# A change to a kernel

A Trainium2 kernel in Tile for eight cores. Each change is traced through the code before it is run; then its result is given, and at the end why.

## The inputs

From the reference program:

~~~python
kernel_name = 'mk_adaln_d1_jaxref_r2_014875'
~~~

The reference program's inputs, by name, type and shape, before any split over the cores:

~~~text
L0_attn_x: bfloat16 [8, 1024, 512]
L0_attn_ln_w: bfloat16 [2, 512]
L0_attn_ln_b: bfloat16 [2, 512]
L0_attn_in_proj_w: bfloat16 [2, 2192, 512]
L0_attn_conv_w: bfloat16 [2, 1152, 4]
L0_attn_conv_b: bfloat16 [2, 1152]
L0_attn_dt_bias: bfloat16 [2, 16]
L0_attn_A_log: bfloat16 [2, 16]
L0_attn_D: bfloat16 [2, 16]
L0_attn_rms_w: bfloat16 [2, 1024]
L0_attn_out_proj_w: bfloat16 [2, 512, 1024]
L0_ffn_W_r: bfloat16 [512, 512]
L0_ffn_W_k: bfloat16 [512, 512]
L0_ffn_W_v: bfloat16 [512, 512]
L0_ffn_mu_r: bfloat16 [512]
L0_ffn_mu_k: bfloat16 [512]
L0_c: bfloat16 [8, 512]
L0_wmod: bfloat16 [512, 3072]
~~~

## The kernel

This version passes the check below.

~~~python
import concourse.bass as bass
import concourse.tile as tile
from concourse import mybir
from concourse.masks import make_identity, make_upper_triangular
from concourse.kernels.custom_comms.mesh import tile_mesh_allgather_device
F32 = mybir.dt.float32
I32 = mybir.dt.int32
BF = mybir.dt.bfloat16
ACT = mybir.ActivationFunctionType
OP = mybir.AluOpType
D = 512
DI = 1024
NH = 16
HD = 64
DP = 2192
L = 1024
L_CH = L // 128
EPS = 1e-5
LN2 = 0.6931471805599453
GROUPS = [list(range(8))]
def input_shard_spec():
    b = ("core_a", "core_b", "hbm")
    return {"L0_attn_x": (b, None, None), "L0_c": (b, None)}
def kernel(tc, ins, outs):
    nc = tc.nc
    out = outs[0]
    x_in = ins["L0_attn_x"]
    v, s, g, t = nc.vector, nc.scalar, nc.gpsimd, nc.tensor
    with (
        tc.sbuf_pool(name="const", bufs=1) as const,
        tc.sbuf_pool(name="work", bufs=2) as work,
        tc.sbuf_pool(name="small", bufs=2) as small,
        tc.psum_pool(name="psum", bufs=2) as psum,
        tc.tile_pool(name="dram", bufs=3, space=bass.MemoryType.DRAM) as dram,
    ):
        PS_BUFS = {"p0": 2, "p1": 2, "h0": 1, "h1": 1, "f": 2}
        def P(tag, shape=(128, 512), dt=F32):
            return psum.tile(list(shape), dt, name=f"ps_{tag}", bufs=PS_BUFS[tag])
        def W(name, shape, dt=BF, bufs=2):
            return work.tile(list(shape), dt, name=name, bufs=bufs)
        def G2(l, shape, dt=BF):
            return work.tile(list(shape), dt, name=f"g2_{l}", bufs=5)
        def TH(l):
            return work.tile([128, 512], BF, name=f"th{l}", bufs=2)
        cr4 = W("sz0", [4, 128])
        nc.sync.dma_start(out=cr4[:], in_=ins["L0_c"][:, :].rearrange("o (k p) -> (o k) p", p=128))
        wm_view = ins["L0_wmod"][:, :].rearrange("(k p) n -> p k n", p=128)
        def load_wmod(i):
            res = []
            for q in range(2):
                w = G2(1, [128, 2, 512])
                nc.sync.dma_start(out=w[:], in_=wm_view[:, 2 * q:2 * q + 2, i * 512:(i + 1) * 512])
                res += [w[:, 0, :], w[:, 1, :]]
            return res
        def load_x(c, name="xt"):
            xt = W(name, [128, D])
            nc.sync.dma_start(out=xt[:], in_=x_in[0, c * 128:(c + 1) * 128, :])
            return xt
        wm_pre = {1: load_wmod(1)}
        x_pre = {0: load_x(0)}
        wm_pre[0] = load_wmod(0)
        winT, woT = [], []
        for l in range(2):
            winT.append(const.tile([128, 4, DP], BF, name=f"winT{l}"))
            woT.append(const.tile([128, 8, D], BF, name=f"woT{l}"))
        wf = {n: const.tile([128, 4, D], BF, name=f"w{n}T") for n in "rkv"}
        vrow = W("sz1", [40, 128], bufs=1)
        rows = ((0, ins["L0_attn_ln_w"][:, :].rearrange("l (k p) -> (l k) p", p=128)),
                (8, ins["L0_attn_ln_b"][:, :].rearrange("l (k p) -> (l k) p", p=128)),
                (16, ins["L0_attn_rms_w"][:, :].rearrange("l (k p) -> (l k) p", p=128)),
                (32, ins["L0_ffn_mu_r"][:].rearrange("(k p) -> k p", p=128)),
                (36, ins["L0_ffn_mu_k"][:].rearrange("(k p) -> k p", p=128)))
        for r0, ap in rows:
            nc.scalar.dma_start(out=vrow[r0:r0 + ap.shape[0]], in_=ap)
        rb = const.tile([128, 3, 2, NH], BF, name="rb")
        for i, n in enumerate(("dt_bias", "A_log", "D")):
            nc.gpsimd.dma_start(out=rb[:, i], in_=ins[f"L0_attn_{n}"][:, :].unsqueeze(0).to_broadcast([128, 2, NH]))
        wrow = W("sz0", [18, 512])
        nc.scalar.dma_start(out=wrow[:], in_=ins["L0_attn_conv_w"][:, :, :].rearrange("l (f p) q -> (l f) (p q)", p=128))
        for a, b in ((2176, 2192), (1024, 1600), (1600, 2176), (0, 1024)):
            nc.sync.dma_start_transpose(out=winT[0][:, :, a:b], in_=ins["L0_attn_in_proj_w"][0, a:b, :])
        nc.sync.dma_start_transpose(out=woT[0][:], in_=ins["L0_attn_out_proj_w"][0])
        def late_weights():
            for a, b in ((1024, 2192), (0, 1024)):
                nc.sync.dma_start_transpose(out=winT[1][:, :, a:b], in_=ins["L0_attn_in_proj_w"][1, a:b, :])
            nc.sync.dma_start_transpose(out=woT[1][:], in_=ins["L0_attn_out_proj_w"][1])
            for n in "krv":
                nc.sync.dma_start_transpose(out=wf[n][:], in_=ins[f"L0_ffn_W_{n}"][:, :])
        crow = const.tile([128, 1152], BF, name="crow")
        v.memset(crow[:], 0.0)
        for l in range(2):
            nc.gpsimd.dma_start(out=crow[32 * l:32 * l + 1], in_=ins["L0_attn_conv_b"][l].unsqueeze(0))
        ident = const.tile([128, 128], BF, name="ident")
        make_identity(nc, ident[:])
        mhalf = const.tile([128, 1], F32, name="mhalf")
        v.memset(mhalf[:], -0.5)
        pc0 = P("p0", (128, 4), BF)
        t.transpose(pc0[:], cr4[:], ident[0:4, 0:4])
        cf = small.tile([128, 4], F32, name="cf", bufs=1)
        th0 = small.tile([128, 4], F32, name="cth", bufs=1)
        s.activation(th0[:], pc0[:], ACT.Tanh, scale=0.5)
        v.tensor_scalar(out=cf[:], in0=pc0[:], scalar1=0.5, scalar2=None, op0=OP.mult)
        csf = const.tile([128, 4], F32, name="csf")
        v.scalar_tensor_tensor(out=csf[:], in0=th0[:], scalar=1.0, in1=cf[:], op0=OP.add, op1=OP.mult)
        cs = const.tile([128, 3, 4], BF, name="cs")
        for i in range(3):
            v.tensor_copy(out=cs[:, i], in_=csf[:])
            if i < 2:
                v.tensor_tensor(out=csf[:], in0=csf[:], in1=cs[:, i], op=OP.subtract)
        def make_csb(parts=3):
            res = []
            for i in range(parts):
                pb = TH(i % 2) if i < 2 else W("thf", [128, 512], bufs=1)
                v.tensor_copy(out=pb[:].rearrange("p (k m) -> p k m", k=4), in_=cs[:, i].unsqueeze(2).to_broadcast([128, 4, 128]))
                res.append(pb)
            return res
        csb = make_csb(1)
        def mod_row(i, csb, parts=3):
            w = wm_pre.pop(i, None) or load_wmod(i)
            ps = P("p1")
            for q in range(parts):
                for k in range(4):
                    t.matmul(ps[:], csb[q][:, 128 * k:128 * k + 128], w[k], start=q + k == 0, stop=q + k == parts + 2)
            return ps
        ca1 = const.tile([128, D], BF, name="ca1")
        v.tensor_scalar(out=ca1[:], in0=mod_row(1, csb, 1)[:], scalar1=1.0, scalar2=None, op0=OP.add)
        sa = const.tile([128, D], BF, name="sa")
        s.copy(out=sa[:], in_=mod_row(0, csb, 1)[:])
        pv0 = P("p0", (128, 40), BF)
        t.transpose(pv0[:], vrow[:], ident[0:40, 0:40])
        vcol = const.tile([128, 40], F32, name="vcol")
        v.tensor_copy(out=vcol[:], in_=pv0[:])
        lnw = [vcol[:, 0:4], vcol[:, 4:8]]
        lnb = [vcol[:, 8:12], vcol[:, 12:16]]
        rmsw = [vcol[:, 16:24], vcol[:, 24:32]]
        mur, muk = vcol[:, 32:36], vcol[:, 36:40]
        dtb, negA, diag = [], [], []
        for l in range(2):
            dtb.append(rb[:, 0, l])
            na = const.tile([128, NH], F32, name=f"negA{l}")
            s.activation(na[:], rb[:, 1, l], ACT.Exp)
            v.tensor_scalar(out=na[:], in0=na[:], scalar1=-1.0, scalar2=None, op0=OP.mult)
            negA.append(na)
        U = const.tile([128, 128], BF, name="U")
        make_upper_triangular(nc, U[:], 1.0, True)
        ones = const.tile([128, 128], BF, name="ones")
        g.memset(ones[:], 1.0)
        Lt, Rt, C0t, C1t, Btt, Pt, Ft = {}, {}, {}, {}, {}, {}, {}
        for i, key in enumerate(((0, 0), (0, 1), (1, 0), (1, 1))):
            lt = const.tile([99, 2, 128], BF, name=f"Lt{i}")
            if i == 0:
                g.memset(lt[:], 0.0)
                for q in range(2):
                    sl = lt[0:96, q, 64 * q:64 * q + 64]
                    g.affine_select(out=sl, in_=sl, compare_op=OP.is_ge, fill=-1e9, base=-32,
                                    pattern=[[-1, 64]], channel_multiplier=1)
                g.memset(lt[0:32], 0.0)
                g.memset(lt[96:99], 1.0)
                for q, fill in enumerate((0.0, -1e9)):
                    sl = lt[96:99, :, 64 * q:64 * q + 64]
                    g.affine_select(out=sl, in_=sl, compare_op=OP.is_ge, fill=fill, base=1,
                                    pattern=[[0, 2], [0, 64]], channel_multiplier=-1)
            else:
                v.tensor_copy(out=lt[:], in_=Lt[0, 0][:])
            Lt[key] = lt
            c0 = const.tile([128, 128], BF, name=f"C0{i}")
            c1 = const.tile([128, 128], BF, name=f"C1{i}")
            v.memset(c0[64:128], 0.0)
            v.memset(c1[0:64], 0.0)
            C0t[key], C1t[key] = c0, c1
            Ft[key] = const.tile([96, 128], BF, name=f"Ft{i}")
            pt = const.tile([128, 4, 32], BF, name=f"Pt{i}")
            v.memset(pt[:], 0.0)
            Pt[key] = pt
        for i in range(2):
            rt = const.tile([99, NH, 128], BF, name=f"Rt{i}")
            if i == 0:
                v.memset(rt[:], 0.0)
                r2 = rt[0:96].rearrange("p h (q t) -> p (h q) t", q=2)
                g.affine_select(out=r2, in_=r2, compare_op=OP.not_equal, fill=1.0, base=-32,
                                pattern=[[0, 2 * NH], [-1, 64]], channel_multiplier=1)
                for p0 in (0, -16):
                    g.affine_select(out=rt[0:32], in_=rt[0:32], compare_op=OP.not_equal, fill=-1.0, base=p0,
                                    pattern=[[-1, NH], [0, 128]], channel_multiplier=1)
                v.memset(rt[96:99, :, 0:64], 1.0)
            else:
                v.tensor_copy(out=rt[:], in_=Rt[0][:])
            Rt[i] = rt
            bt = const.tile([128, 192], BF, name=f"Bt{i}")
            v.memset(bt[:], 0.0)
            Btt[i] = bt
        hot = []
        for l in range(2):
            o = const.tile([128, 128], BF, name=f"hot{l}")
            v.memset(o[:], 0.0)
            v.memset(o[32 * l:32 * l + 1], 1.0)
            hot.append(o)
        pw0 = P("p0", (128, 4, 18), BF)
        wr = wrow[:].rearrange("r (p q) -> r q p", q=4)
        for q in range(4):
            t.transpose(pw0[:, q, :], wr[:, q, :], ident[0:18, 0:18])
        cw = const.tile([128, 18, 4], BF, name="cw")
        v.tensor_scalar(out=cw[:], in0=pw0[:].rearrange("p q f -> p f q"), scalar1=0.5, scalar2=None, op0=OP.mult)
        cwf = const.tile([128, 18, 4], F32, name="cwf")
        v.tensor_copy(out=cwf[:], in_=cw[:])
        def layer_consts(l, eng):
            cr = crow[32 * l:32 * l + 1]
            v.tensor_scalar(out=cr, in0=cr, scalar1=0.5, scalar2=None, op0=OP.mult)
            dg = const.tile([128, 36, 128], BF, name=f"diag{l}")
            wq = cw[:, 9 * l:9 * l + 9].rearrange("p f q -> p (f q)")
            wqf = cwf[:, 9 * l:9 * l + 9].rearrange("p f q -> p (f q)")
            for a in (32, 0, 8, 16, 24):
                b = min(a + 8, 36)
                if l == 0 and a in (8, 24):
                    for i in range(a, b):
                        s.activation(dg[:, i], ident[:], ACT.Copy, scale=wqf[:, i:i + 1])
                    continue
                eng.tensor_tensor(out=dg[:, a:b], in0=ident[:].unsqueeze(1).to_broadcast([128, b - a, 128]),
                                  in1=wq[:, a:b].unsqueeze(2).to_broadcast([128, b - a, 128]), op=OP.mult)
            diag.append(dg)
        late = {}
        def late_mod():
            csb2 = make_csb()
            def gate(i, mul):
                ps = mod_row(i, csb2)
                sg = G2(1, [128, D], F32)
                v.tensor_scalar(out=sg[:], in0=ps[:], scalar1=0.0, scalar2=2.0 * mul, op0=OP.is_ge, op1=OP.mult)
                v.tensor_scalar(out=sg[:], in0=sg[:], scalar1=-mul, scalar2=None, op0=OP.add)
                ab = G2(1, [128, D], F32)
                s.activation(ab[:], ps[:], ACT.Abs)
                v.tensor_scalar(out=ab[:], in0=ab[:], scalar1=0.25, scalar2=None, op0=OP.max)
                o = const.tile([128, D], BF, name=f"gate{i}")
                v.tensor_tensor(out=o[:], in0=sg[:], in1=ab[:], op=OP.mult)
                return o
            late["ga"] = gate(2, 1.0)
            late["gb"] = gate(5, 0.5)
            ps = P("p1")
            for j in range(8):
                if j % 4 == 0:
                    w = load_wmod(3 + j // 4)
                for k in range(4):
                    c0 = j % 4 * 128
                    t.matmul(ps[:, j:j + 1], w[k][:, c0:c0 + 128], cs[:, 0, k:k + 1], start=k == 0, stop=k == 3)
            sbc = const.tile([128, 8], F32, name="sbc")
            v.tensor_copy(out=sbc[:], in_=ps[:, 0:8])
            v.tensor_scalar(out=sbc[:, 4:8], in0=sbc[:, 4:8], scalar1=1.0, scalar2=None, op0=OP.add)
            late["sbc"] = sbc
        def fold_rms(l, eng):
            for k in range(8):
                eng.tensor_scalar(out=woT[l][:, k, :], in0=woT[l][:, k, :], scalar1=rmsw[l][:, k:k + 1], scalar2=None,
                                op0=OP.mult)
        def stats(src, sf):
            st = small.tile([128, 6], F32, name=f"st{sf}")
            v.bn_stats(out=st[:], in_=src)
            mv = small.tile([128, 2], F32, name=f"mv{sf}")
            v.bn_aggr(out=mv[:], in_=st[:])
            rs = small.tile([128, 1], F32, name=f"rs{sf}")
            v.tensor_scalar(out=rs[:], in0=mv[:, 1:2], scalar1=EPS, scalar2=None, op0=OP.add)
            g.tensor_tensor(out=rs[:], in0=rs[:], in1=mhalf[:], op=OP.pow)
            return mv, rs
        def layernorm(src, sf):
            mv, rs = stats(src, sf)
            n = W(f"hn{sf}", [128, D], bufs=1)
            v.tensor_scalar(out=n[:], in0=src, scalar1=mv[:, 0:1], scalar2=rs[:], op0=OP.subtract, op1=OP.mult)
            return n
        def transposed(src, wcol, bcol, dst, off, tag):
            ps = P(tag, (128, 4, 128), BF)
            for k in range(4):
                t.transpose(ps[:, k, :], src[:, k * 128:(k + 1) * 128], ident[:])
            for k in range(4):
                if k % 2:
                    s.activation(dst[:, k, off:off + 128], ps[:, k, :], ACT.Identity, scale=wcol[:, k:k + 1],
                                 bias=bcol[:, k:k + 1])
                else:
                    v.tensor_scalar(out=dst[:, k, off:off + 128], in0=ps[:, k, :], scalar1=wcol[:, k:k + 1],
                                    scalar2=bcol[:, k:k + 1], op0=OP.mult, op1=OP.add)
        hres = {}
        state = [[None, None], [None, None]]
        rawprev = [None, None]
        def make_h0(c):
            hres[c] = W("h", [128, D], bufs=8)
            xt = x_pre.pop(c, None) or load_x(c)
            mv, rs = stats(xt[:], "x")
            h0 = W("h0t", [128, D], F32, bufs=1)
            v.scalar_tensor_tensor(out=h0[:], in0=xt[:], scalar=mv[:, 0:1], in1=ca1[:], op0=OP.subtract, op1=OP.mult)
            v.scalar_tensor_tensor(out=hres[c][:], in0=h0[:], scalar=rs[:], in1=sa[:], op0=OP.mult, op1=OP.add)
        def mamba_head(l, c):
            key = (l, c % 2)
            Wi = winT[l]
            ht = f"h{l}"
            if l == 0:
                make_h0(c)
            n = layernorm(hres[c][:], l)
            hT = W(f"hT{l}", [128, 4, 128])
            transposed(n, lnw[l], lnb[l], hT, 0, ht)
            pdt = P(ht, (128, NH))
            for k in range(4):
                t.matmul(pdt[:], hT[:, k, :], Wi[:, k, 2176:2192], start=k == 0, stop=k == 3)
            def sm(name, bufs=1):
                return small.tile([128, NH], F32, name=f"{name}{l}", bufs=bufs)
            X = sm("X")
            v.tensor_tensor(out=X[:], in0=pdt[:], in1=dtb[l], op=OP.add)
            u = sm("u")
            v.scalar_tensor_tensor(out=u[:], in0=X[:], scalar=-1.0, in1=X[:], op0=OP.mult, op1=OP.min)
            s.activation(u[:], u[:], ACT.Exp)
            y0 = sm("y0")
            v.tensor_scalar(out=y0[:], in0=u[:], scalar1=-0.30685282, scalar2=1.0, op0=OP.mult, op1=OP.add)
            v.tensor_tensor(out=y0[:], in0=y0[:], in1=u[:], op=OP.mult)
            E0 = sm("E0")
            s.activation(E0[:], y0[:], ACT.Exp)
            den, num = sm("den"), sm("num")
            v.scalar_tensor_tensor(out=den[:], in0=u[:], scalar=1.0, in1=E0[:], op0=OP.add, op1=OP.add)
            v.scalar_tensor_tensor(out=num[:], in0=u[:], scalar=1.0, in1=E0[:], op0=OP.add, op1=OP.subtract)
            v.reciprocal(out=den[:], in_=den[:])
            v.tensor_tensor(out=num[:], in0=num[:], in1=den[:], op=OP.mult)
            v.scalar_tensor_tensor(out=y0[:], in0=num[:], scalar=2.0, in1=y0[:], op0=OP.mult, op1=OP.add)
            dt = sm("dt")
            v.scalar_tensor_tensor(out=dt[:], in0=X[:], scalar=0.0, in1=y0[:], op0=OP.max, op1=OP.add)
            a = sm("a")
            v.tensor_tensor(out=a[:], in0=dt[:], in1=negA[l][:], op=OP.mult)
            ab = small.tile([128, 2, NH], BF, name=f"ab{l}")
            v.tensor_copy(out=ab[:, 0], in_=a[:])
            v.tensor_tensor(out=ab[:, 1], in0=a[:], in1=ab[:, 0], op=OP.subtract)
            ld = sm("ld")
            v.tensor_scalar(out=ld[:], in0=dt[:].bitcast(I32), scalar1=LN2 / 2 ** 23, scalar2=-(127 - 0.043) * LN2,
                            op0=OP.mult, op1=OP.add)
            E1 = sm("E0")
            s.activation(E1[:], ld[:], ACT.Exp)
            den, num = sm("den"), sm("num")
            v.tensor_tensor(out=den[:], in0=dt[:], in1=E1[:], op=OP.add)
            v.tensor_tensor(out=num[:], in0=dt[:], in1=E1[:], op=OP.subtract)
            v.reciprocal(out=den[:], in_=den[:])
            v.tensor_tensor(out=num[:], in0=num[:], in1=den[:], op=OP.mult)
            v.scalar_tensor_tensor(out=ld[:], in0=num[:], scalar=2.0, in1=ld[:], op0=OP.mult, op1=OP.add)
            raw = W(f"raw{l}", [128, 9, 131])
            if rawprev[l] is None:
                g.memset(raw[:, :, 0:3], 0.0)
            else:
                g.tensor_copy(out=raw[:, :, 0:3], in_=rawprev[l][:, :, 128:131])
            rawprev[l] = raw
            for f0 in (8, 0, 4):
                nf = 1 if f0 == 8 else 4
                ps = P(ht, (128, nf, 128))
                for f in range(nf):
                    for k in range(4):
                        o = DI + (f0 + f) * 128
                        t.matmul(ps[:, f, :], Wi[:, k, o:o + 128], hT[:, k, :], start=k == 0, stop=k == 3)
                s.copy(out=raw[:, f0:f0 + nf, 3:131], in_=ps[:])
            pc = P(ht, (128, 2, NH))
            for i, wgt in enumerate((U, ones)):
                for j in range(2):
                    t.matmul(pc[:, i], wgt[:], ab[:, j], start=j == 0, stop=j == 1)
            e = sm("e", 2)
            s.activation(e[:], pc[:, 0], ACT.Exp)
            dend = small.tile([128, 8], F32, name=f"dend{l}")
            s.activation(dend[0:64], pc[0:64, 1, 0:8], ACT.Exp)
            s.activation(dend[64:128], pc[64:128, 1, 8:16], ACT.Exp)
            cc = sm("cc")
            v.tensor_tensor(out=cc[:], in0=pc[:, 0], in1=ld[:], op=OP.subtract)
            P_ = Pt[key]
            v.tensor_copy(out=P_[:, 0, 0:NH], in_=cc[:])
            v.tensor_tensor(out=P_[:, 0, NH:32], in0=cc[:], in1=P_[:, 0, 0:NH], op=OP.subtract)
            v.tensor_copy(out=P_[:, 2, 0:NH], in_=pc[:, 0])
            v.tensor_tensor(out=P_[:, 2, NH:32], in0=pc[:, 0], in1=P_[:, 2, 0:NH], op=OP.subtract)
            wv = sm("wv", 2)
            v.tensor_tensor(out=wv[:], in0=pc[:, 1], in1=cc[:], op=OP.subtract)
            s.activation(wv[:], wv[:], ACT.Exp)
            pT = P(ht, (128, 128), BF)
            t.transpose(pT[:], P_[:].rearrange("p q h -> p (q h)"), ident[:])
            v.tensor_copy(out=Lt[key][0:32], in_=pT[0:32].unsqueeze(1).to_broadcast([32, 2, 128]))
            v.tensor_copy(out=Ft[key][64:96], in_=pT[64:96])
            pb = P(ht, (128, 128))
            t.matmul(pb[:], crow[:, 1024:1152], hot[l][:], start=True, stop=False)
            for k in range(4):
                t.matmul(pb[:], diag[l][:, 32 + k, :], raw[:, 8, k:k + 128], start=False, stop=k == 3)
            tb = W("tb", [128, 128])
            s.activation(tb[:], pb[:], ACT.Tanh)
            BC = W(f"BC{l}", [128, 128])
            v.scalar_tensor_tensor(out=BC[:], in0=tb[:], scalar=1.0, in1=pb[:], op0=OP.add, op1=OP.mult)
            nc.sync.dma_start(out=C0t[key][0:64], in_=BC[64:128])
            g.tensor_copy(out=C1t[key][64:128], in_=BC[64:128])
            return dict(hT=hT, e=e, dend=dend, wv=wv, raw=raw, BC=BC)
        def mamba_chunk(l, c, ctx):
            key = (l, c % 2)
            Wi, tag = winT[l], f"p{l}"
            hT, e, dend, wv, raw, BC = (ctx[n] for n in ("hT", "e", "dend", "wv", "raw", "BC"))
            C0, C1, Lc = C0t[key], C1t[key], Lt[key]
            last = l == 1 and c == L_CH - 1
            Rc = Rt[l]
            nc.sync.dma_start(out=Rc[96:98].rearrange("o h t -> o (h t)"), in_=Ft[key][64:96, :])
            xs = W(f"xs{l}", [128, NH, HD])
            xs2 = xs[:].rearrange("p h d -> p (h d)")
            for n in range(2):
                px = P(tag)
                t.matmul(px[:], hot[l][:], crow[:, n * 512:(n + 1) * 512], start=True, stop=False)
                for f in range(4):
                    for k in range(4):
                        t.matmul(px[:, f * 128:(f + 1) * 128], raw[:, 4 * n + f, k:k + 128],
                                 diag[l][:, (4 * n + f) * 4 + k, :], start=False, stop=(k == 3 and f == 3))
                tx = TH(l)
                s.activation(tx[:], px[:], ACT.Tanh)
                v.scalar_tensor_tensor(out=xs2[:, n * 512:(n + 1) * 512], in0=tx[:], scalar=1.0, in1=px[:], op0=OP.add, op1=OP.mult)
            sz = W(f"sz{l}", [128, DI], bufs=2 - l)
            for n in range(2):
                pz = P(tag)
                for k in range(4):
                    t.matmul(pz[:], hT[:, k, :], Wi[:, k, n * 512:(n + 1) * 512], start=k == 0, stop=k == 3)
                tz = TH(l)
                s.activation(tz[:], pz[:], ACT.Tanh, scale=0.5)
                v.scalar_tensor_tensor(out=sz[:, n * 512:(n + 1) * 512], in0=tz[:], scalar=1.0, in1=pz[:], op0=OP.add, op1=OP.mult)
            if c < L_CH - 1:
                xw = G2(l, [128, NH, HD])
                g.tensor_tensor(out=xw[:], in0=xs[:], in1=wv[:].unsqueeze(2).to_broadcast([128, NH, HD]), op=OP.mult)
            xd = G2(l, [128, NH, HD])
            g.tensor_tensor(out=xd[:], in0=xs[:], in1=rb[:, 2, l].unsqueeze(2).to_broadcast([128, NH, HD]), op=OP.mult)
            pg = P(tag, (128, 2, 128))
            t.matmul(pg[:, 0, :], BC[:], C0[:], start=True, stop=True)
            t.matmul(pg[:, 1, :], BC[:], ident[:], start=True, stop=True)
            G = W(f"G{l}", [128, 128])
            s.copy(out=G[:], in_=pg[:, 0, :])
            Bt = Btt[l]
            s.copy(out=Bt[:, 64:128], in_=pg[:, 1, 0:HD])
            M = []
            for n in range(2):
                m = G2(l, [128, 8, 128])
                for q in range(2):
                    pe = P(tag, (128, 8, 64))
                    t.matmul(pe[:], Lc[:, q, :], Rc[:, 8 * n:8 * n + 8, 64 * q:64 * q + 64], start=True, stop=True)
                    s.activation(m[:, :, 64 * q:64 * q + 64], pe[:], ACT.Exp)
                v.tensor_tensor(out=m[:], in0=m[:], in1=G[:].unsqueeze(1).to_broadcast([128, 8, 128]), op=OP.mult)
                M.append(m)
            Sf, Sb = state[l]
            t1 = None
            if c > 0:
                t1 = G2(l, [128, NH, HD])
                for n, Cn in enumerate((C0, C1)):
                    pi = P(tag, (128, 8, HD))
                    t.matmul(pi[:].rearrange("p h d -> p (h d)"), Cn[:], Sb[:], start=True, stop=True)
                    v.tensor_tensor(out=t1[:, 8 * n:8 * n + 8], in0=pi[:],
                                    in1=e[:, 8 * n:8 * n + 8].unsqueeze(2).to_broadcast([128, 8, HD]), op=OP.mult)
                if not last:
                    g.tensor_tensor(out=t1[:], in0=t1[:], in1=xd[:], op=OP.add)
            if c < L_CH - 1:
                pst = P(tag)
                t.matmul(pst[:], Bt[:, 64:192], xw[:, 0:8, :].rearrange("p h d -> p (h d)"), start=True, stop=False)
                t.matmul(pst[:], Bt[:, 0:128], xw[:, 8:16, :].rearrange("p h d -> p (h d)"), start=False, stop=True)
                if c == 0:
                    Sf = const.tile([128, 512], F32, name=f"S{l}")
                    v.tensor_copy(out=Sf[:], in_=pst[:])
                else:
                    g.tensor_tensor(out=Sf[:].rearrange("p (h d) -> p h d", h=8), in0=Sf[:].rearrange("p (h d) -> p h d", h=8),
                                    in1=dend[:].unsqueeze(2).to_broadcast([128, 8, HD]), op=OP.mult)
                    v.tensor_tensor(out=Sf[:], in0=Sf[:], in1=pst[:], op=OP.add)
                Sb = W(f"Sb{l}", [128, 512], bufs=1)
                s.copy(out=Sb[:], in_=Sf[:])
                state[l] = [Sf, Sb]
            for n in range(2):
                py = P(tag)
                adds = [t1] if t1 is not None and not last else [xd] if t1 is None else [xd, t1]
                for i, ad in enumerate(adds):
                    t.matmul(py[:], ident[:], ad[:, 8 * n:8 * n + 8, :].rearrange("p h d -> p (h d)"), start=i == 0, stop=False)
                for h in range(8):
                    t.matmul(py[:, h * HD:(h + 1) * HD], M[n][:, h, :], xs[:, 8 * n + h, :], start=False, stop=h == 7)
                hs = slice(n * 512, (n + 1) * 512)
                v.tensor_tensor(out=sz[:, hs], in0=py[:], in1=sz[:, hs], op=OP.mult)
            sq = W("junk", [128, DI], bufs=1)
            ss = small.tile([128, 1], F32, name=f"ss{l}")
            s.activation(sq[:], sz[:], ACT.Square, accum_out=ss[:])
            v.tensor_scalar(out=ss[:], in0=ss[:], scalar1=1.0 / DI, scalar2=4 * EPS, op0=OP.mult, op1=OP.add)
            g.tensor_tensor(out=ss[:], in0=ss[:], in1=mhalf[:], op=OP.pow)
            pyt = P(tag, (128, 8, 128), BF)
            for k in range(8):
                t.transpose(pyt[:, k, :], sz[:, k * 128:(k + 1) * 128], ident[:])
            yT = G2(l, [128, 8, 128])
            if last:
                v.tensor_copy(out=yT[:], in_=pyt[:])
            else:
                s.copy(out=yT[:], in_=pyt[:])
            po = P(tag)
            for k in range(8):
                t.matmul(po[:], yT[:, k, :], woT[l][:, k, :], start=k == 0, stop=k == 7)
            v.scalar_tensor_tensor(out=hres[c][:], in0=po[:], scalar=ss[:], in1=hres[c][:], op0=OP.mult, op1=OP.add)
        fprev = [None]
        def ffn(c):
            ew = v if c == L_CH - 1 else g
            x1 = W("x1", [128, D], F32)
            ew.tensor_tensor(out=x1[:], in0=hres[c][:], in1=late["ga"][:], op=OP.mult)
            ew.tensor_tensor(out=x1[:], in0=x1[:], in1=load_x(c, "xf")[:], op=OP.add)
            n = layernorm(x1[:], "f")
            fT = W("fT", [128, 4, 130])
            if fprev[0] is None:
                g.memset(fT[:, :, 0:2], 0.0)
            else:
                g.tensor_copy(out=fT[:, :, 0:2], in_=fprev[0][:, :, 128:130])
            fprev[0] = fT
            sbc = late["sbc"]
            transposed(n, sbc[:, 4:8], sbc[:, 0:4], fT, 2, "f")
            dl = W("dl", [128, 4, 128], bufs=1)
            ew.tensor_tensor(out=dl[:], in0=fT[:, :, 2:130], in1=fT[:, :, 1:129], op=OP.subtract)
            mix = []
            for nm, mu in (("xk", muk), ("xr", mur)):
                m = W(nm, [128, 4, 128], bufs=1)
                for k in range(4):
                    v.scalar_tensor_tensor(out=m[:, k, :], in0=dl[:, k, :], scalar=mu[:, k:k + 1], in1=fT[:, k, 1:129],
                                           op0=OP.mult, op1=OP.add)
                mix.append(m)
            xk, xr = mix
            ka = W("ka", [128, 4, 128], bufs=1)
            pk = P("f", (128, 4, 128))
            for m in range(4):
                for k in range(4):
                    t.matmul(pk[:, m, :], wf["k"][:, k, m * 128:(m + 1) * 128], xk[:, k, :], start=k == 0, stop=k == 3)
            s.activation(ka[:], pk[:], ACT.Relu)
            s.activation(ka[:], ka[:], ACT.Square)
            pr = P("f")
            for k in range(4):
                t.matmul(pr[:], xr[:, k, :], wf["r"][:, k, :], start=k == 0, stop=k == 3)
            tr = W("thf", [128, 512], bufs=1)
            s.activation(tr[:], pr[:], ACT.Tanh, scale=0.5)
            pv = P("f")
            for k in range(4):
                t.matmul(pv[:], ka[:, k, :], wf["v"][:, k, :], start=k == 0, stop=k == 3)
            rv = W("rv", [128, D], F32, bufs=1)
            v.scalar_tensor_tensor(out=rv[:], in0=tr[:], scalar=1.0, in1=pv[:], op0=OP.add, op1=OP.mult)
            ew.tensor_tensor(out=rv[:], in0=rv[:], in1=late["gb"][:], op=OP.mult)
            o = W("o", [128, D])
            ew.tensor_tensor(out=o[:], in0=rv[:], in1=x1[:], op=OP.add)
            allo = dram.tile([8, 128, D], BF, name="allo")
            tile_mesh_allgather_device(tc, allo[:], o[:], "R P F -> S R P F", replica_groups=GROUPS)
            nc.sync.dma_start(out=out[:, c * 128:(c + 1) * 128, :], in_=allo[:])
        layer_consts(0, v)
        H = {(0, 0): mamba_head(0, 0)}
        fold_rms(0, v)
        for st in range(L_CH + 2):
            c0, c1, cf_ = st, st - 1, st - 2
            if 0 <= c1 < L_CH:
                H[1, c1] = mamba_head(1, c1)
            if c0 + 1 < L_CH:
                H[0, c0 + 1] = mamba_head(0, c0 + 1)
            if c0 < L_CH:
                mamba_chunk(0, c0, H[0, c0])
            if 0 <= c1 < L_CH:
                mamba_chunk(1, c1, H[1, c1])
            if 0 <= cf_ < L_CH:
                ffn(cf_)
            if st == 0:
                late_weights()
                layer_consts(1, g)
                fold_rms(1, g)
                late_mod()
~~~

## The check

Each version is built for the chip and then run in the instruction-level simulator with its race detector on. The run must end, and the outputs must be finite and agree with the reference within bounds. A version can fail by a data race, a semaphore race, a deadlock, NaN or inf, wrong values, a read of memory that it has not written, or a refusal by the build. The simulator fills memory that was never written with NaN and refuses most reads of bytes that still belong to an earlier tile. Tile gives a tile its slot at its first write; tiles of one tag take their slots in the order in which the code first writes them, while other ready work may be reordered; a deadlock over slots is found when the kernel is built.

## Change 1, to the kernel above

~~~diff
--- before.py
+++ after.py
@@ -33,7 +33,7 @@
         tc.psum_pool(name="psum", bufs=2) as psum,
         tc.tile_pool(name="dram", bufs=3, space=bass.MemoryType.DRAM) as dram,
     ):
-        PS_BUFS = {"p0": 2, "p1": 2, "h0": 1, "h1": 1, "f": 2}
+        PS_BUFS = {"a": 2, "p0": 2, "p1": 2, "h": 1, "f": 1}
         def P(tag, shape=(128, 512), dt=F32):
             return psum.tile(list(shape), dt, name=f"ps_{tag}", bufs=PS_BUFS[tag])
         def W(name, shape, dt=BF, bufs=2):
@@ -64,7 +64,7 @@
             winT.append(const.tile([128, 4, DP], BF, name=f"winT{l}"))
             woT.append(const.tile([128, 8, D], BF, name=f"woT{l}"))
         wf = {n: const.tile([128, 4, D], BF, name=f"w{n}T") for n in "rkv"}
-        vrow = W("sz1", [40, 128], bufs=1)
+        vrow = W("sz1", [40, 128])
         rows = ((0, ins["L0_attn_ln_w"][:, :].rearrange("l (k p) -> (l k) p", p=128)),
                 (8, ins["L0_attn_ln_b"][:, :].rearrange("l (k p) -> (l k) p", p=128)),
                 (16, ins["L0_attn_rms_w"][:, :].rearrange("l (k p) -> (l k) p", p=128)),
@@ -218,6 +218,10 @@
                 eng.tensor_tensor(out=dg[:, a:b], in0=ident[:].unsqueeze(1).to_broadcast([128, b - a, 128]),
                                   in1=wq[:, a:b].unsqueeze(2).to_broadcast([128, b - a, 128]), op=OP.mult)
             diag.append(dg)
+        mub = {}
+        for nm, mu in (("r", mur), ("k", muk)):
+            mub[nm] = const.tile([128, 4, 128], BF, name=f"mub{nm}")
+            g.tensor_copy(out=mub[nm][:], in_=mu.unsqueeze(2).to_broadcast([128, 4, 128]))
         late = {}
         def late_mod():
             csb2 = make_csb()
@@ -268,7 +272,7 @@
             for k in range(4):
                 t.transpose(ps[:, k, :], src[:, k * 128:(k + 1) * 128], ident[:])
             for k in range(4):
-                if k % 2:
+                if k:
                     s.activation(dst[:, k, off:off + 128], ps[:, k, :], ACT.Identity, scale=wcol[:, k:k + 1],
                                  bias=bcol[:, k:k + 1])
                 else:
@@ -287,7 +291,7 @@
         def mamba_head(l, c):
             key = (l, c % 2)
             Wi = winT[l]
-            ht = f"h{l}"
+            ht = "h"
             if l == 0:
                 make_h0(c)
             n = layernorm(hres[c][:], l)
@@ -391,7 +395,7 @@
             xs = W(f"xs{l}", [128, NH, HD])
             xs2 = xs[:].rearrange("p h d -> p (h d)")
             for n in range(2):
-                px = P(tag)
+                px = P("a")
                 t.matmul(px[:], hot[l][:], crow[:, n * 512:(n + 1) * 512], start=True, stop=False)
                 for f in range(4):
                     for k in range(4):
@@ -400,9 +404,9 @@
                 tx = TH(l)
                 s.activation(tx[:], px[:], ACT.Tanh)
                 v.scalar_tensor_tensor(out=xs2[:, n * 512:(n + 1) * 512], in0=tx[:], scalar=1.0, in1=px[:], op0=OP.add, op1=OP.mult)
-            sz = W(f"sz{l}", [128, DI], bufs=2 - l)
+            sz = W(f"sz{l}", [128, DI])
             for n in range(2):
-                pz = P(tag)
+                pz = P("a")
                 for k in range(4):
                     t.matmul(pz[:], hT[:, k, :], Wi[:, k, n * 512:(n + 1) * 512], start=k == 0, stop=k == 3)
                 tz = TH(l)
@@ -498,11 +502,10 @@
             dl = W("dl", [128, 4, 128], bufs=1)
             ew.tensor_tensor(out=dl[:], in0=fT[:, :, 2:130], in1=fT[:, :, 1:129], op=OP.subtract)
             mix = []
-            for nm, mu in (("xk", muk), ("xr", mur)):
+            for nm, mu in (("xk", mub["k"]), ("xr", mub["r"])):
                 m = W(nm, [128, 4, 128], bufs=1)
-                for k in range(4):
-                    v.scalar_tensor_tensor(out=m[:, k, :], in0=dl[:, k, :], scalar=mu[:, k:k + 1], in1=fT[:, k, 1:129],
-                                           op0=OP.mult, op1=OP.add)
+                v.tensor_tensor(out=m[:], in0=dl[:], in1=mu[:], op=OP.mult)
+                v.tensor_tensor(out=m[:], in0=m[:], in1=fT[:, :, 1:129], op=OP.add)
                 mix.append(m)
             xk, xr = mix
             ka = W("ka", [128, 4, 128], bufs=1)
@@ -528,23 +531,20 @@
             allo = dram.tile([8, 128, D], BF, name="allo")
             tile_mesh_allgather_device(tc, allo[:], o[:], "R P F -> S R P F", replica_groups=GROUPS)
             nc.sync.dma_start(out=out[:, c * 128:(c + 1) * 128, :], in_=allo[:])
+        items = [(0, 0), (0, 1), (0, 2), (1, 0), (0, 3), (1, 1), (0, 4), (1, 2), (0, 5), (1, 3), (0, 6), (1, 4), (0, 7),
+                 (1, 5), (1, 6), (1, 7)]
         layer_consts(0, v)
-        H = {(0, 0): mamba_head(0, 0)}
+        H = {(0, 0): mamba_head(0, 0), (0, 1): mamba_head(0, 1)}
         fold_rms(0, v)
-        for st in range(L_CH + 2):
-            c0, c1, cf_ = st, st - 1, st - 2
-            if 0 <= c1 < L_CH:
-                H[1, c1] = mamba_head(1, c1)
-            if c0 + 1 < L_CH:
-                H[0, c0 + 1] = mamba_head(0, c0 + 1)
-            if c0 < L_CH:
-                mamba_chunk(0, c0, H[0, c0])
-            if 0 <= c1 < L_CH:
-                mamba_chunk(1, c1, H[1, c1])
-            if 0 <= cf_ < L_CH:
-                ffn(cf_)
-            if st == 0:
+        for i, (l, c) in enumerate(items):
+            mamba_chunk(l, c, H.pop((l, c)))
+            if i + 2 < len(items):
+                H[items[i + 2]] = mamba_head(*items[i + 2])
+            if i == 0:
                 late_weights()
                 layer_consts(1, g)
                 fold_rms(1, g)
                 late_mod()
+            if i >= 1 and items[i - 1][0] == 1:
+                ffn(items[i - 1][1])
+        ffn(7)
~~~

### Trace

1. The hunks, in order.
 - `PS_BUFS`: tags a 2, p0 2, p1 2, h 1, f 1; h0 and h1 go, f falls from 2.
 - `vrow` under tag `sz1` at the default of 2 buffers.
 - New `mub` const tiles [128, 4, 128] bf16, filled on GpSimd from `mur` and `muk`.
 - `transposed`: `if k:`, so k = 1, 2, 3 go to ScalarE and k = 0 to VectorE.
 - `ht = "h"`: both layers' heads share one PSUM slot.
 - `px` and `pz` move to tag `a`; `sz1` has 2 buffers.
 - ffn mixing: two full-width `tensor_tensor` in place of four `scalar_tensor_tensor`.
 - Schedule: `items`, heads two items ahead, ffn one item behind.

2. PSUM banks. 2+2+2+1+1 = 8, each slot one 2 KiB bank. The largest tiles are 512 fp32 or (128, 8, 128) bf16, 2048 B each. All eight banks are used, none over.

3. SBUF space. Growth is 2048 B (sz1) plus 2×1024 B (mub) = 4096 B, so the total is added in bytes per partition.
 - const: winT 35072, woT 16384, wf 12288, rb 192, crow 2304, ident 256, mhalf/csf/cs 96, ca1 and sa 2048, vcol 160, negA 128, U and ones 512, Lt 2048, C0/C1 2048, Ft 1024, Pt 1024, Rt 8192, Bt 768, hot 512, cw 160, cwf 288, diag 18432, gates 2048, sbc 32, S 4096, mub 2048. Sum 112160.
 - work: sz0 4096, sz1 4096, g2 20480, th 4096, xt 2048, thf 1024, h 8192, hn 3072, h0t 2048, hT 4096, raw 9472, tb 512, BC 1024, xs 8192, G 1024, Sb 2048, junk 2048, x1 4096, xf 2048, fT 2112, dl 1024, xk/xr 2048, ka 1024, rv 2048, o 2048. Sum 94016.
 - small: about 3136.
 - Total 209312. The Trainium skill's SBUF page gives about 208 KiB usable, 212992 B. About 3680 B remain. Whether `tile_mesh_allgather_device` takes SBUF of its own is not printed; the printed lines fit.

4. `mub` fill. The line is `g.tensor_copy(out=mub[nm][:], in_=mu.unsqueeze(2).to_broadcast([128, 4, 128]))`. `mur` and `muk` are columns 32:40 of `vcol`, which `v.tensor_copy(out=vcol[:], in_=pv0[:])` writes earlier; `vrow` rows 0 to 39 are all covered by the five DMAs. Both operands are in SBUF, so GpSimd may run it. The values came in as bf16, so the bf16 copy of mu is exact.

5. Mixing. `m = dl*mub` then `m = m + fT[:, :, 1:129]`, shapes [128, 4, 128] throughout, all starting at partition 0, so the differing-quadrant hazard does not arise. The in-place second operation covers the same elements one for one, and Tile orders the read after the write. The product now rounds to bf16 before the add: a relative 2^-9 of the product, then the same rounding of the sum. `dl`, `fT` and `m` are bf16 already, so this is of the order of existing errors.

6. `transposed`. ScalarE takes three columns with fp32 `[128,1]` scale and bias, the form k = 1 already had. Could VectorE and ScalarE read the bank together and collide? The tile has one tag and Tile's bank tracking serializes two engines on one bank.

7. Tag `h` with one slot. In a head the tiles are the transpose `ps`, `pdt`, three `ps`, `pc`, `pT`, `pb`. Does any outlive the next one's first write? `ps` is last read by the hT activations, before `pdt`; `pdt` by `X`; each conv `ps` by `s.copy`. `pc` is last read by `wv` at `in0=pc[:, 1]`, coded before `t.transpose(pT...)`. `pT` is read by the Lt and Ft copies before `pb`; `pb` by tanh and the BC operation. At most one is live, and the next head starts after those reads in code. No cycle.

8. Tag `f` with one slot. Transpose, then `pk` (read by Relu before `pr`), `pr` (read by Tanh before `pv`), `pv` (read by `rv`). One live at a time. Tag `a`: each `px` and `pz` is finished with by its multiply before two further ones are needed.

9. Schedule, first trips. Heads (0,0), (0,1); chunk (0,0); head (0,2); then the late weights and constants; chunk (0,1); head (1,0); chunk (0,2); head (0,3); chunk (1,0); head (1,1). Head (1,0) finds `diag[1]` appended and `winT[1]` loading from i = 0, and `hres[0]` updated by chunk (0,0). Chunk (1,0) at i = 3 follows `fold_rms(1, g)`.

10. Are two heads live per layer enough for 2 buffers and for the parity key? Heads (0,0) and (0,1) use keys of parity 0 and 1. Head (0,2) rewrites `C0t`, `Lt`, `Ft`, `Pt` of parity 0 only after chunk (0,0) in code, and takes slots of hT, raw, e, wv, dend, BC that chunk (0,0) has finished with. `raw` of (0,1) copied its three columns from (0,0) before that. Middle: at i = 7 chunk (1,2) runs, then head (1,3); layer 1 has no other live head. Tail: after i = 12, head (1,6) with (1,5) live, parities 0 and 1; after i = 13, chunk (1,5) done, head (1,7). Never three.

11. Head (1,c) against chunk (0,c): the closest cases are c = 0, head after i = 1 and chunk at i = 0, and c = 7, head after i = 13 and chunk at i = 12. Others have more room. `Sf`, `Sb`, `Rt[l]` and `Btt[l]` advance per layer in ascending c, as the items list gives each layer's c in order; Tile's tracked dependencies hold the single-buffered Rt against its next DMA.

12. ffn. Layer 1 items are at 3, 5, 7, 9, 11, 13, 14, 15; ffn(0..6) run at i = 4, 6, 8, 10, 12, 14, 15, and ffn(7) last. Each c once, ascending, so `fprev` is right, and `hres[c]` is final. All 16 H entries are created and popped once; at i = 14 and 15 no head is asked for.

13. G2 and TH. A middle chunk uses xw, xd, two m, t1, yT in five slots; yT can take xw's slot, whose last read is `pst`, earlier. In late_mod, `csb2` holds th0, th1 and thf until its last mod_row, and no chunk lies in between. The head moved before late_mod uses neither tag. Releases depend only on earlier code, so no slot cycle.

14. Weighing. No fault was found in dependencies, banks, slots or values. The riskiest new access is head (0,2) and later heads rewriting parity-keyed tiles under a two-item lookahead; the code order, chunk (l,c) before head (l,c+2), closes it. The residual doubt is SBUF, with some 3.6 KB to spare on the printed lines. The forecast is a pass.

Verdict before the run: it passes the check (chance of passing: 83 in 100).

### Result

The version passed the check.

## Why change 1 passed

A near version deadlocked:

~~~text
concourse.bass_interp.DeadlockException: Deadlock detected!
Tile xf_3537 (needed by I-3538, InstDMACopy from kernel.py::57) is waiting for a slot of tag 'xf' (without tag= or offset=, a tile's tag is its name) of pool 'work' (bufs=2); all of that tag's slots are held by xf_2202, xf_2870.
Tile hn0_1919 (needed by I-1920, InstTensorScalarPtr from kernel.py::268) is waiting for a slot of tag 'hn0' (without tag= or offset=, a tile's tag is its name) of pool 'work' (bufs=1); all of that tag's slots are held by hn0_1338.
[cut]
~~~

From that version to this one:

~~~diff
--- before.py
+++ after.py
@@ -538,7 +538,7 @@
         fold_rms(0, v)
         for i, (l, c) in enumerate(items):
+            mamba_chunk(l, c, H.pop((l, c)))
             if i + 2 < len(items):
                 H[items[i + 2]] = mamba_head(*items[i + 2])
-            mamba_chunk(l, c, H.pop((l, c)))
             if i == 0:
                 late_weights()
~~~

The order inside the loop could most easily have broken. `mamba_chunk(l, c, H.pop((l, c)))` now stands before the head two items ahead, so at most two heads of a layer are live, as `BC{l}` with two buffers and the parity key `(l, c % 2)` need.

The near version wrote head (0,2) before chunk (0,0). Then BC of (0,2) needs a slot held by BC of (0,0), and that is freed only after both `pg` matmuls of chunk (0,0) have read it, the first being `t.matmul(pg[:, 0, :], BC[:], C0[:], ...)`. That first matmul reads `C0t[(0, 0)]`, whose last writer before it in code is, in the near version, head (0,2)'s `nc.sync.dma_start(out=C0t[key][0:64], in_=BC[64:128])`, from the very BC that lacks a slot. The cycle closes.

The printed lines of the message name victims, not this pair; the rest is cut. Likely `pb` of head (0,2) keeps the single `h` slot, the head (0,3) cannot transpose, so `hn0_1338` stays held and `hn0_1919` of the next layer-0 head waits; `xf_3537` is further downstream.

The rule comes from the code and the tag rule: when all of a tag's slots are held, at least one of them must be able to come free without any use of its tile depending on the tile that is waiting. The earlier kernel looked one head ahead, so it too held two. Tile finds such a cycle while building.

On a chip. No chip run of this version is shown, and a pass in the simulator leaves that open.

The trace in hindsight. Step 10 decided it: head (0,2) rewrites the parity-0 tiles and takes hT, raw, e, wv, dend and BC slots "only after chunk (0,0) in code", and no layer has three heads live. Step 14 names the same access. Recounted: 112160, 94016, 3136 and 209312 bytes, 3680 left; eight banks; the item indices, the ffn turns and the tail at i = 12 and 13.

One figure is off: step 5 gives the bf16 rounding of the product as a relative 2^-9, but with seven stored fraction bits it can reach about 2^-8. Its conclusion, an error of the order of those already present, is unchanged. 

Step 3 left open the SBUF that `tile_mesh_allgather_device` takes, whose lines are not printed; the pass settles that the build had room. It also settles that the bf16 mixing of step 5 stays within the check. Neither was derived from printed lines alone.

To carry over. When a schedule prefetches stages further ahead, count the live stages per tag and per parity-keyed constant at each loop position. Check that the consumer of the oldest stage stands in code before the producer that reuses its slot and its constants.
